# A change to a kernel

A Trainium2 kernel in Tile. Each change is traced through the code before it is run; then its result is given, and at the end why.

## The inputs

The reference program's inputs, by name, type and shape:

~~~text
x: float32 [16, 128, 256]
ctx_1024: float32 [16, 128, 256]
g_xattn: float32 [1]
g_ffn: float32 [1]
L0_xattn_wq: float32 [256, 256]
L0_xattn_bq: float32 [256]
L0_xattn_wk: float32 [256, 256]
L0_xattn_bk: float32 [256]
L0_xattn_wv: float32 [256, 256]
L0_xattn_bv: float32 [256]
L0_xattn_wo: float32 [256, 256]
L0_xattn_bo: float32 [256]
L0_ffn_ln_gamma: float32 [256]
L0_ffn_ln_beta: float32 [256]
L0_ffn_Wr: float32 [8, 256]
L0_ffn_W12: float32 [8, 2048, 256]
L0_ffn_W3: float32 [8, 256, 1024]
~~~

## The kernel

This version passes the check below.

~~~python
from contextlib import ExitStack
import concourse.bass as bass
import concourse.tile as tile
from concourse import mybir
from concourse.masks import make_identity
from concourse._compat import with_exitstack
F32 = mybir.dt.float32
BF16 = mybir.dt.bfloat16
I32 = mybir.dt.int32
AF = mybir.ActivationFunctionType
ALU = mybir.AluOpType
AX = mybir.AxisListType
PSUM = bass.MemoryType.PSUM
DRAM = bass.MemoryType.DRAM
P = 128
D = 256
DC = D // P
NB = 16
NT = NB * P
GB = 4
NG = NB // GB
GT = GB * P
H = 16
HD = D // H
NS = 4
E = 8
K = 2
FF = 1024
FC = FF // P
CAP = 640
CT = CAP // P
NA = E * CT
HALF = CAP // 2
LN_EPS = 1e-5
CLAMP = 10000.0
MASKED = -1e30
@with_exitstack
def flamingo_block(
    ctx: ExitStack,
    tc: tile.TileContext,
    x: bass.AP,
    ctxT: bass.AP,
    g_xattn: bass.AP,
    g_ffn: bass.AP,
    wqT: bass.AP,
    bq: bass.AP,
    wkT: bass.AP,
    bk: bass.AP,
    wvT: bass.AP,
    bv: bass.AP,
    woT: bass.AP,
    bo: bass.AP,
    gamma: bass.AP,
    beta: bass.AP,
    wrT: bass.AP,
    w12T: bass.AP,
    w3T: bass.AP,
    out: bass.AP,
):
    nc = tc.nc
    const = ctx.enter_context(tc.tile_pool(name="const", bufs=1))
    dram = ctx.enter_context(tc.tile_pool(name="dram", bufs=1, space=DRAM))
    wpool = ctx.enter_context(tc.tile_pool(name="wpool", bufs=2))
    xn_d = dram.tile([NT, D], F32, name="xn_d")
    y_d = dram.tile([E * CAP, D], F32, name="y_d")
    xs = []
    ctxs = []
    def load_group(g):
        xg = const.tile([P, GB, D], F32, name=f"x_{g}")
        nc.sync.dma_start(xg, x[g * GB : (g + 1) * GB].rearrange("b t d -> t b d"))
        xs.append(xg)
        cg = const.tile([P, DC, GT], F32, name=f"ctx_{g}")
        nc.sync.dma_start(
            cg, ctxT[:, g * GT : (g + 1) * GT].rearrange("(c p) t -> p c t", p=P)
        )
        ctxs.append(cg)
    def load_square(src, name):
        t = const.tile([P, DC, D], F32, name=name)
        nc.sync.dma_start(t, src.rearrange("(c p) o -> p c o", p=P))
        return t
    def load_col(src, name):
        t = const.tile([P, DC], F32, name=name)
        with nc.allow_non_contiguous_dma(reason="one bias per partition"):
            nc.scalar.dma_start(t, src.rearrange("(c p) -> p c", p=P))
        return t
    def load_row(src, name, n=D):
        t = const.tile([P, n], F32, name=name)
        nc.scalar.dma_start(t, src.partition_broadcast(P))
        return t
    load_group(0)
    wk_sb = load_square(wkT, "wk_sb")
    wq_sb = load_square(wqT, "wq_sb")
    wv_sb = load_square(wvT, "wv_sb")
    wo_sb = load_square(woT, "wo_sb")
    wr_sb = const.tile([P, DC, E], F32, name="wr_sb")
    nc.sync.dma_start(wr_sb, wrT.rearrange("(c p) e -> p c e", p=P))
    bk_sb = load_col(bk, "bk_sb")
    bq_sb = load_col(bq, "bq_sb")
    bv_sb = load_row(bv, "bv_sb")
    bo_sb = load_row(bo, "bo_sb")
    ga_sb = load_row(gamma, "ga_sb")
    be_sb = load_row(beta, "be_sb")
    gx_sb = load_row(g_xattn, "gx_sb", 1)
    gf_sb = load_row(g_ffn, "gf_sb", 1)
    for g in range(1, NG):
        load_group(g)
    def load_expert(e):
        w12 = wpool.tile([P, DC, 2 * FF], F32, tag="w12", name=f"w12_{e}")
        for c in range(DC):
            nc.sync.dma_start(w12[:, c, :], w12T[e, c * P : (c + 1) * P, :])
        w3 = wpool.tile([P, FC, D], F32, tag="w3", name=f"w3_{e}")
        nc.sync.dma_start(w3, w3T[e].rearrange("(c p) d -> p c d", p=P))
        return w12, w3
    weights = {0: load_expert(0), 1: load_expert(1)}
    ident = const.tile([P, P], F32, name="ident")
    make_identity(nc, ident)
    ident_b = const.tile([P, P], BF16, name="ident_b")
    nc.vector.tensor_copy(ident_b, ident)
    causal = const.tile([P, 4, P], BF16, name="causal")
    nc.gpsimd.memset(causal, 0.0)
    nc.gpsimd.affine_select(
        out=causal,
        in_=causal,
        compare_op=ALU.is_ge,
        fill=MASKED,
        base=0,
        pattern=[[0, 4], [-1, P]],
        channel_multiplier=1,
    )
    lower = const.tile([P, P], F32, name="lower")
    nc.gpsimd.memset(lower, 1.0)
    nc.gpsimd.affine_select(
        out=lower,
        in_=lower,
        compare_op=ALU.is_gt,
        fill=0.0,
        base=0,
        pattern=[[1, P]],
        channel_multiplier=-1,
    )
    ones = const.tile([P, P], F32, name="ones")
    nc.gpsimd.memset(ones, 1.0)
    iota_i = const.tile([P, P], I32, name="iota_i")
    nc.gpsimd.iota(iota_i, pattern=[[1, P]], base=0, channel_multiplier=0)
    iota_f = const.tile([P, P], F32, name="iota_f")
    nc.vector.tensor_copy(iota_f, iota_i)
    tok_i = const.tile([P, NB], I32, name="tok_i")
    nc.gpsimd.iota(tok_i, pattern=[[P, NB]], base=0, channel_multiplier=1)
    tok_f = const.tile([P, NB], F32, name="tok_f")
    nc.vector.tensor_copy(tok_f, tok_i)
    par = const.tile([P, 2], F32, name="par")
    idv = ident.rearrange("p (s a j) -> p s a j", s=NS, a=2)
    for a in range(2):
        nc.vector.tensor_reduce(par[:, a : a + 1], idv[:, :, a, :], AX.XY, ALU.add)
    minus_half = const.tile([P, GB], F32, name="minus_half")
    nc.gpsimd.memset(minus_half, -0.5)
    tgx = const.tile([P, 1], F32, name="tgx")
    nc.scalar.activation(tgx, gx_sb, AF.Tanh)
    tgf = const.tile([P, 1], F32, name="tgf")
    nc.scalar.activation(tgf, gf_sb, AF.Tanh)
    v_aug = const.tile([P, NB, H, HD + 1], F32, name="v_aug")
    nc.gpsimd.memset(v_aug[:, :, :, HD : HD + 1], 1.0)
    logits = const.tile([P, NB, E], F32, name="logits")
    tok_of = const.tile([P, NA], I32, name="tok_of")
    gidx = const.tile([P, K, NB], I32, name="gidx")
    wsel = const.tile([P, K, NB], F32, name="wsel")
    with tc.tile_pool(name="grp", bufs=2) as grp, tc.tile_pool(
        name="wk", bufs=3
    ) as wk, tc.tile_pool(name="small", bufs=4) as small, tc.tile_pool(
        name="ps_s", bufs=3, space=PSUM
    ) as ps_s, tc.tile_pool(name="ps_t", bufs=2, space=PSUM) as ps_t, tc.tile_pool(
        name="ps_o", bufs=1, space=PSUM
    ) as ps_o, tc.tile_pool(name="ps_m", bufs=2, space=PSUM) as ps_m:
        def norm_stats(src, n):
            st = small.tile([P, GB, 6], F32, tag="st", name="st")
            mv = small.tile([P, GB, 2], F32, tag="mv", name="mv")
            for i in range(n):
                nc.vector.bn_stats(st[:, i, :], src[:, i, :])
                nc.vector.bn_aggr(mv[:, i, :], st[:, i, :])
            ve = small.tile([P, GB], F32, tag="ve", name="ve")
            nc.vector.tensor_scalar(ve[:, :n], mv[:, :n, 1], LN_EPS, None, ALU.add)
            rs = small.tile([P, GB], F32, tag="rs", name="rs")
            nc.gpsimd.tensor_tensor(rs[:, :n], ve[:, :n], minus_half[:, :n], ALU.pow)
            return mv, rs
        def normalize(dst, src, mv, rs, i):
            nc.vector.tensor_scalar(
                dst, src, mv[:, i, 0:1], rs[:, i : i + 1], ALU.subtract, ALU.mult
            )
        for g in range(NG):
            xg = xs[g]
            cg = ctxs[g]
            keo = grp.tile([P, DC, GB, 2, P], F32, tag="keo", name=f"keo_{g}")
            for oc in range(DC):
                pk = ps_m.tile([P, GT], F32, tag="m", name=f"pk_{g}_{oc}")
                for c in range(DC):
                    nc.tensor.matmul(
                        pk,
                        lhsT=wk_sb[:, c, oc * P : (oc + 1) * P],
                        rhs=cg[:, c, :],
                        start=(c == 0),
                        stop=(c == DC - 1),
                    )
                for a in range(2):
                    nc.vector.tensor_scalar(
                        keo[:, oc, :, a, :],
                        pk.rearrange("p (b t) -> p b t", b=GB),
                        bk_sb[:, oc : oc + 1],
                        par[:, a : a + 1],
                        ALU.add,
                        ALU.mult,
                    )
            for b in range(GB):
                pv = ps_m.tile([P, D], F32, tag="m", name=f"pv_{g}_{b}")
                for c in range(DC):
                    nc.tensor.matmul(
                        pv,
                        lhsT=cg[:, c, b * P : (b + 1) * P],
                        rhs=wv_sb[:, c, :],
                        start=(c == 0),
                        stop=(c == DC - 1),
                    )
                nc.vector.tensor_tensor(
                    v_aug[:, g * GB + b, :, 0:HD],
                    pv.rearrange("p (h d) -> p h d", h=H),
                    bv_sb.rearrange("p (h d) -> p h d", h=H),
                    ALU.add,
                )
            mv, rs = norm_stats(xg, GB)
            xn = grp.tile([P, GB, D], F32, tag="xn", name=f"xn_{g}")
            for b in range(GB):
                normalize(xn[:, b, :], xg[:, b, :], mv, rs, b)
            xnT = grp.tile([P, DC, GT], F32, tag="xnT", name=f"xnT_{g}")
            for c in range(DC):
                pt = ps_m.tile([P, GT], F32, tag="m", name=f"pt_{g}_{c}")
                for b in range(GB):
                    nc.tensor.transpose(
                        pt[:, b * P : (b + 1) * P], xn[:, b, c * P : (c + 1) * P], ident
                    )
                nc.scalar.copy(xnT[:, c, :], pt)
            qT = grp.tile([P, DC, GT], F32, tag="qT", name=f"qT_{g}")
            for oc in range(DC):
                pq = ps_m.tile([P, GT], F32, tag="m", name=f"pq_{g}_{oc}")
                for c in range(DC):
                    nc.tensor.matmul(
                        pq,
                        lhsT=wq_sb[:, c, oc * P : (oc + 1) * P],
                        rhs=xnT[:, c, :],
                        start=(c == 0),
                        stop=(c == DC - 1),
                    )
                nc.vector.tensor_scalar(
                    qT[:, oc, :], pq, bq_sb[:, oc : oc + 1], HD**-0.5, ALU.add, ALU.mult
                )
            xn2 = grp.tile([P, GB, D], F32, tag="xn2", name=f"xn2_{g}")
            for b in range(GB):
                t = g * GB + b
                po = ps_o.tile([P, H, HD + 1], F32, tag="o", name=f"po_{t}")
                for s in range(NS):
                    rows = slice(32 * s, 32 * s + 32)
                    psc = ps_s.tile([P, 2 * DC, P], F32, tag="s", name=f"ps_{t}_{s}")
                    nc.tensor.matmul(psc, lhsT=ident_b, rhs=causal, start=True, stop=False)
                    for oc in range(DC):
                        nc.tensor.matmul(
                            psc[:, 2 * oc : 2 * oc + 2, :],
                            lhsT=qT[rows, oc, b * P : (b + 1) * P],
                            rhs=keo[rows, oc, b, :, :],
                            start=False,
                            stop=(oc == DC - 1),
                        )
                    mx = small.tile([P, 2 * DC], F32, tag="mx", name=f"mx_{t}_{s}")
                    nc.vector.tensor_reduce(mx, psc, AX.X, ALU.max)
                    pr = wk.tile([P, 2 * DC, P], F32, tag="pr", name=f"pr_{t}_{s}")
                    nc.vector.tensor_tensor(
                        pr, psc, mx.unsqueeze(2).to_broadcast([P, 2 * DC, P]), ALU.subtract
                    )
                    nc.scalar.activation(pr, pr, AF.Exp)
                    ppt = ps_t.tile([P, 2 * DC, P], F32, tag="t", name=f"pp_{t}_{s}")
                    for j in range(2 * DC):
                        nc.tensor.transpose(ppt[:, j, :], pr[:, j, :], ident)
                    prT = wk.tile([P, 2 * DC, P], F32, tag="prT", name=f"prT_{t}_{s}")
                    nc.scalar.copy(prT, ppt)
                    for j in range(2 * DC):
                        h = (j // 2) * (H // DC) + 2 * s + j % 2
                        nc.tensor.matmul(
                            po[:, h, :],
                            lhsT=prT[:, j, :],
                            rhs=v_aug[:, t, h, :],
                            start=True,
                            stop=True,
                        )
                rden = small.tile([P, H], F32, tag="rden", name=f"rden_{t}")
                nc.vector.reciprocal(rden, po[:, :, HD])
                o = wk.tile([P, H, HD], F32, tag="o", name=f"o_{t}")
                nc.vector.tensor_tensor(
                    o, po[:, :, 0:HD], rden.unsqueeze(2).to_broadcast([P, H, HD]), ALU.mult
                )
                of = o.rearrange("p h d -> p (h d)")
                pot = ps_m.tile([P, DC, P], F32, tag="m", name=f"pot_{t}")
                for c in range(DC):
                    nc.tensor.transpose(pot[:, c, :], of[:, c * P : (c + 1) * P], ident)
                oT = wk.tile([P, DC, P], F32, tag="oT", name=f"oT_{t}")
                nc.scalar.copy(oT, pot)
                pp = ps_m.tile([P, D], F32, tag="m", name=f"pp_{t}")
                for c in range(DC):
                    nc.tensor.matmul(
                        pp,
                        lhsT=oT[:, c, :],
                        rhs=wo_sb[:, c, :],
                        start=(c == 0),
                        stop=(c == DC - 1),
                    )
                att = wk.tile([P, D], F32, tag="att", name=f"att_{t}")
                nc.vector.tensor_tensor(att, pp, bo_sb, ALU.add)
                nc.vector.scalar_tensor_tensor(
                    xg[:, b, :], att, tgx[:, 0:1], xg[:, b, :], ALU.mult, ALU.add
                )
                x1 = xg[:, b : b + 1, :]
                mv, rs = norm_stats(x1, 1)
                hn = wk.tile([P, 1, D], F32, tag="hn", name=f"hn_{t}")
                normalize(hn[:, 0, :], xg[:, b, :], mv, rs, 0)
                mv, rs = norm_stats(hn, 1)
                h2 = wk.tile([P, D], F32, tag="h2", name=f"h2_{t}")
                normalize(h2, hn[:, 0, :], mv, rs, 0)
                nc.gpsimd.tensor_tensor(h2, h2, ga_sb, ALU.mult)
                nc.gpsimd.tensor_tensor(xn2[:, b, :], h2, be_sb, ALU.add)
                pxt = ps_m.tile([P, DC, P], F32, tag="m", name=f"pxt_{t}")
                for c in range(DC):
                    nc.tensor.transpose(
                        pxt[:, c, :], xn2[:, b, c * P : (c + 1) * P], ident
                    )
                x2T = wk.tile([P, DC, P], F32, tag="x2T", name=f"x2T_{t}")
                nc.scalar.copy(x2T, pxt)
                pl = ps_m.tile([P, E], F32, tag="m", name=f"pl_{t}")
                for c in range(DC):
                    nc.tensor.matmul(
                        pl,
                        lhsT=x2T[:, c, :],
                        rhs=wr_sb[:, c, :],
                        start=(c == 0),
                        stop=(c == DC - 1),
                    )
                nc.vector.tensor_scalar(
                    logits[:, t, :], pl, CLAMP, -CLAMP, ALU.min, ALU.max
                )
            nc.sync.dma_start(
                xn_d[g * GT : (g + 1) * GT, :].rearrange("(b t) d -> t b d", t=P), xn2
            )
        def rt(name, shape=(P, NB, E)):
            return small.tile(list(shape), F32, tag=name, name=name, bufs=1)
        def over_e(v):
            return v.unsqueeze(2).to_broadcast([P, NB, E])
        iota_e = iota_f[:, 0:E].unsqueeze(1).to_broadcast([P, NB, E])
        lmax = rt("lmax", (P, NB))
        nc.vector.tensor_reduce(lmax, logits, AX.X, ALU.max)
        z = rt("z")
        nc.vector.tensor_tensor(z, logits, over_e(lmax), ALU.subtract)
        probs = rt("probs")
        nc.scalar.activation(probs, z, AF.Exp)
        den = rt("den", (P, NB))
        nc.vector.tensor_reduce(den, probs, AX.X, ALU.add)
        nc.vector.tensor_scalar(den, den, 1e-12, None, ALU.add)
        nc.vector.reciprocal(den, den)
        nc.vector.tensor_tensor(probs, probs, over_e(den), ALU.mult)
        some = rt("some")
        nc.vector.tensor_scalar(some, probs, 0.0, None, ALU.is_gt)
        key = rt("key")
        nc.vector.tensor_tensor(key, z, some, ALU.mult)
        nc.vector.tensor_scalar(some, some, -1.0, 1e5, ALU.add, ALU.mult)
        nc.vector.tensor_tensor(key, key, some, ALU.add)
        onehot = []
        eidx = rt("eidx", (P, K, NB))
        for k in range(K):
            top = rt(f"top{k}", (P, NB))
            nc.vector.tensor_reduce(top, key, AX.X, ALU.max)
            cand = rt(f"cand{k}")
            nc.vector.tensor_tensor(cand, key, over_e(top), ALU.is_equal)
            nc.vector.tensor_scalar(cand, cand, -float(E), float(E), ALU.mult, ALU.add)
            nc.vector.tensor_tensor(cand, cand, iota_e, ALU.add)
            nc.vector.tensor_reduce(eidx[:, k, :], cand, AX.X, ALU.min)
            oh = rt(f"oh{k}")
            nc.vector.tensor_tensor(oh, iota_e, over_e(eidx[:, k, :]), ALU.is_equal)
            onehot.append(oh)
            if k + 1 < K:
                nc.vector.scalar_tensor_tensor(key, oh, -1e6, key, ALU.mult, ALU.add)
        used = rt("used")
        nc.vector.tensor_tensor(used, onehot[0], onehot[1], ALU.add)
        prank = ps_m.tile([P, NB, E], F32, tag="m", name="prank")
        nc.tensor.matmul(prank, lhsT=lower, rhs=used, start=True, stop=True)
        ptot = ps_m.tile([P, NB, E], F32, tag="m", name="ptot")
        nc.tensor.matmul(ptot, lhsT=ones, rhs=used, start=True, stop=True)
        base = rt("base")
        nc.vector.memset(base[:, 0, :], 0.0)
        for i in range(1, NB):
            nc.vector.tensor_tensor(
                base[:, i, :], ptot[:, i - 1, :], base[:, i - 1, :], ALU.add
            )
        rank_e = rt("rank_e")
        nc.vector.tensor_tensor(rank_e, prank, base, ALU.add)
        rank = rt("rank", (P, K, NB))
        tmp = rt("tmp")
        for k in range(K):
            nc.vector.tensor_tensor(tmp, onehot[k], rank_e, ALU.mult)
            nc.vector.tensor_reduce(rank[:, k, :], tmp, AX.X, ALU.add)
            nc.vector.tensor_tensor(tmp, onehot[k], probs, ALU.mult)
            nc.vector.tensor_reduce(wsel[:, k, :], tmp, AX.X, ALU.add)
        kept = rt("kept", (P, K, NB))
        nc.vector.tensor_scalar(kept, rank, float(CAP), None, ALU.is_lt)
        nc.vector.tensor_tensor(wsel, wsel, kept, ALU.mult)
        nc.vector.tensor_scalar(wsel, wsel, tgf[:, 0:1], None, ALU.mult)
        nc.vector.tensor_scalar(rank, rank, float(CAP - 1), None, ALU.min)
        gidx_f = rt("gidx_f", (P, K, NB))
        nc.vector.scalar_tensor_tensor(
            gidx_f, eidx, float(CAP), rank, ALU.mult, ALU.add
        )
        nc.vector.tensor_copy(gidx, gidx_f)
        quo = rt("quo", (P, K, NB))
        nc.vector.tensor_scalar(quo, rank, float(P), None, ALU.is_ge)
        for j in range(2, CT):
            nc.vector.scalar_tensor_tensor(
                quo, rank, float(P * j), quo, ALU.is_ge, ALU.add
            )
        slot_b = rt("slot_b", (P, K, NB))
        nc.vector.scalar_tensor_tensor(slot_b, quo, -float(P), rank, ALU.mult, ALU.add)
        slot_a = rt("slot_a", (P, K, NB))
        nc.vector.scalar_tensor_tensor(slot_a, eidx, float(CT), quo, ALU.mult, ALU.add)
        nc.vector.tensor_scalar(kept, kept, -1.0, -float(P), ALU.add, ALU.mult)
        nc.vector.tensor_tensor(slot_a, slot_a, kept, ALU.add)
        ptok = ps_m.tile([P, NA], F32, tag="m", name="ptok")
        for t in range(NB):
            for k in range(K):
                ohb = wk.tile([P, P], F32, tag="ohb", name=f"ohb_{t}_{k}")
                nc.vector.tensor_scalar(
                    ohb, iota_f, slot_b[:, k, t : t + 1], None, ALU.is_equal
                )
                oha = wk.tile([P, NA], F32, tag="oha", name=f"oha_{t}_{k}")
                nc.vector.tensor_scalar(
                    oha,
                    iota_f[:, 0:NA],
                    slot_a[:, k, t : t + 1],
                    tok_f[:, t : t + 1],
                    ALU.is_equal,
                    ALU.mult,
                )
                nc.tensor.matmul(
                    ptok,
                    lhsT=ohb,
                    rhs=oha,
                    start=(t == 0 and k == 0),
                    stop=(t == NB - 1 and k == K - 1),
                )
        nc.vector.tensor_copy(tok_of, ptok)
    with tc.tile_pool(name="ffn", bufs=2) as ffn, tc.tile_pool(
        name="gat", bufs=4
    ) as gat, tc.tile_pool(name="act", bufs=3) as act, tc.tile_pool(
        name="pf_t", bufs=2, space=PSUM
    ) as pf_t, tc.tile_pool(name="pf_g", bufs=2, space=PSUM) as pf_g, tc.tile_pool(
        name="pf_y", bufs=2, space=PSUM
    ) as pf_y:
        def gather_expert(e):
            bufT = ffn.tile([P, DC, CAP], F32, tag="bufT", name=f"bufT_{e}")
            for s in range(CT):
                a = e * CT + s
                xr = gat.tile([P, D], F32, tag="xr", name=f"xr_{a}")
                nc.gpsimd.indirect_dma_start(
                    out=xr,
                    out_offset=None,
                    in_=xn_d,
                    in_offset=bass.IndirectOffsetOnAxis(ap=tok_of[:, a : a + 1], axis=0),
                )
                pt = pf_t.tile([P, DC, P], F32, tag="t", name=f"pxr_{a}")
                for c in range(DC):
                    nc.tensor.transpose(pt[:, c, :], xr[:, c * P : (c + 1) * P], ident)
                nc.scalar.copy(bufT[:, :, s * P : (s + 1) * P], pt)
            return bufT
        bufT = gather_expert(0)
        for e in range(E):
            w12, w3 = weights.pop(e)
            hT = ffn.tile([P, FC, CAP], F32, tag="hT", name=f"hT_{e}")
            nxt = None
            for hf in range(2):
                cols = slice(hf * HALF, (hf + 1) * HALF)
                for f in range(FC):
                    pg = pf_g.tile([P, HALF], F32, tag="g", name=f"pg_{e}_{hf}_{f}")
                    pu = pf_g.tile([P, HALF], F32, tag="u", name=f"pu_{e}_{hf}_{f}")
                    for ps, f0 in ((pg, f * P), (pu, FF + f * P)):
                        for c in range(DC):
                            nc.tensor.matmul(
                                ps,
                                lhsT=w12[:, c, f0 : f0 + P],
                                rhs=bufT[:, c, cols],
                                start=(c == 0),
                                stop=(c == DC - 1),
                            )
                    sg = act.tile([P, HALF], F32, tag="sg", name=f"sg_{e}_{hf}_{f}")
                    nc.scalar.activation(sg, pg, AF.Silu)
                    nc.vector.tensor_tensor(hT[:, f, cols], pu, sg, ALU.mult)
                if hf == 0 and e + 1 < E:
                    nxt = gather_expert(e + 1)
            for s in range(CT):
                py = pf_y.tile([P, D], F32, tag="y", name=f"py_{e}_{s}")
                for f in range(FC):
                    nc.tensor.matmul(
                        py,
                        lhsT=hT[:, f, s * P : (s + 1) * P],
                        rhs=w3[:, f, :],
                        start=(f == 0),
                        stop=(f == FC - 1),
                    )
                ysb = act.tile([P, D], F32, tag="ysb", name=f"ysb_{e}_{s}")
                nc.vector.tensor_copy(ysb, py)
                r0 = e * CAP + s * P
                nc.sync.dma_start(y_d[r0 : r0 + P, :], ysb)
            if e + 2 < E:
                weights[e + 2] = load_expert(e + 2)
            bufT = nxt
        for t in range(NB):
            acc = xs[t // GB][:, t % GB, :]
            for k in range(K):
                yr = gat.tile([P, D], F32, tag=f"yr{k}", name=f"yr_{t}_{k}")
                nc.gpsimd.indirect_dma_start(
                    out=yr,
                    out_offset=None,
                    in_=y_d,
                    in_offset=bass.IndirectOffsetOnAxis(ap=gidx[:, k, t : t + 1], axis=0),
                )
                res = act.tile([P, D], F32, tag=f"res{k}", name=f"res_{t}_{k}")
                nc.vector.scalar_tensor_tensor(
                    res, yr, wsel[:, k, t : t + 1], acc, ALU.mult, ALU.add
                )
                acc = res
            nc.sync.dma_start(out[t], acc)
def _laid_out(inputs):
    import numpy as np
    a = {name: np.asarray(v) for name, v in inputs.items()}
    c = np.ascontiguousarray
    return [
        ("x", c(a["x"])),
        ("ctxT", c(a["ctx_1024"].reshape(NT, D).T)),
        ("g_xattn", c(a["g_xattn"])),
        ("g_ffn", c(a["g_ffn"])),
        ("wqT", c(a["L0_xattn_wq"].T)),
        ("bq", c(a["L0_xattn_bq"])),
        ("wkT", c(a["L0_xattn_wk"].T)),
        ("bk", c(a["L0_xattn_bk"])),
        ("wvT", c(a["L0_xattn_wv"].T)),
        ("bv", c(a["L0_xattn_bv"])),
        ("woT", c(a["L0_xattn_wo"].T)),
        ("bo", c(a["L0_xattn_bo"])),
        ("gamma", c(a["L0_ffn_ln_gamma"])),
        ("beta", c(a["L0_ffn_ln_beta"])),
        ("wrT", c(a["L0_ffn_Wr"].T)),
        ("w12T", c(a["L0_ffn_W12"].transpose(0, 2, 1))),
        ("w3T", c(a["L0_ffn_W3"].transpose(0, 2, 1))),
    ]
def kernel(**inputs):
    import concourse.bacc as _bacc
    import concourse.tile as _tile
    from concourse import mybir as _mybir
    from concourse.bass_utils import run_bass_kernel_spmd as _run
    nc = _bacc.Bacc("TRN2", target_bir_lowering=False, num_devices=1)
    arrays, args = {}, []
    for name, a in _laid_out(inputs):
        arrays[f"in_{name}_dram"] = a
        args.append(
            nc.dram_tensor(
                f"in_{name}_dram", a.shape, _mybir.dt.from_np(a.dtype), kind="ExternalInput"
            ).ap()
        )
    args.append(
        nc.dram_tensor("out_0_dram", (NB, P, D), _mybir.dt.float32, kind="ExternalOutput").ap()
    )
    with _tile.TileContext(nc) as tc:
        flamingo_block(tc, *args)
    r = _run(nc, [arrays], core_ids=[0])
    return r.results[0]["out_0_dram"]
~~~

## The check

Each version is built for the chip and then run in the instruction-level simulator with its race detector on. The run must end, and the outputs must be finite and agree with the reference within bounds. A version can fail by a data race, a semaphore race, a deadlock, NaN or inf, wrong values, a read of memory that it has not written, or a refusal by the build. The simulator fills memory that was never written with NaN and refuses most reads of bytes that still belong to an earlier tile. Tile gives a tile its slot at its first write; tiles of one tag take their slots in the order in which the code first writes them, while other ready work may be reordered; a deadlock over slots is found when the kernel is built.

## Change 1, to the kernel above

~~~diff
--- before.py
+++ after.py
@@ -11,6 +11,7 @@
 ALU = mybir.AluOpType
 AX = mybir.AxisListType
 PSUM = bass.MemoryType.PSUM
+PE = mybir.EngineType.PE
 DRAM = bass.MemoryType.DRAM
 P = 128
 D = 256
@@ -31,6 +32,8 @@
 CT = CAP // P
 NA = E * CT
 HALF = CAP // 2
+HP = P // 2
+NW = 4
 LN_EPS = 1e-5
 CLAMP = 10000.0
 MASKED = -1e30
@@ -116,6 +119,8 @@
     make_identity(nc, ident)
     ident_b = const.tile([P, P], BF16, name="ident_b")
     nc.vector.tensor_copy(ident_b, ident)
+    zeros_b = const.tile([P, D], BF16, name="zeros_b")
+    nc.gpsimd.memset(zeros_b, 0.0)
     causal = const.tile([P, 4, P], BF16, name="causal")
     nc.gpsimd.memset(causal, 0.0)
     nc.gpsimd.affine_select(
@@ -164,6 +169,7 @@
     tok_of = const.tile([P, NA], I32, name="tok_of")
     gidx = const.tile([P, K, NB], I32, name="gidx")
     wsel = const.tile([P, K, NB], F32, name="wsel")
+    width = const.tile([1, E], I32, name="width")
     with tc.tile_pool(name="grp", bufs=2) as grp, tc.tile_pool(
         name="wk", bufs=3
     ) as wk, tc.tile_pool(name="small", bufs=4) as small, tc.tile_pool(
@@ -394,6 +400,15 @@
             nc.vector.tensor_tensor(
                 base[:, i, :], ptot[:, i - 1, :], base[:, i - 1, :], ALU.add
             )
+        count = rt("count", (P, E))
+        nc.vector.tensor_tensor(count, ptot[:, NB - 1, :], base[:, NB - 1, :], ALU.add)
+        over = rt("over", (P, E))
+        nc.vector.tensor_scalar(over, count, float(2 * P), None, ALU.is_gt)
+        for j in range(3, CT):
+            nc.vector.scalar_tensor_tensor(
+                over, count, float(P * j), over, ALU.is_gt, ALU.add
+            )
+        nc.vector.tensor_copy(width, over[0:1, :])
         rank_e = rt("rank_e")
         nc.vector.tensor_tensor(rank_e, prank, base, ALU.add)
         rank = rt("rank", (P, K, NB))
@@ -453,11 +468,11 @@
         name="gat", bufs=4
     ) as gat, tc.tile_pool(name="act", bufs=3) as act, tc.tile_pool(
         name="pf_t", bufs=2, space=PSUM
-    ) as pf_t, tc.tile_pool(name="pf_g", bufs=2, space=PSUM) as pf_g, tc.tile_pool(
+    ) as pf_t, tc.tile_pool(name="pf_g", bufs=1, space=PSUM) as pf_g, tc.tile_pool(
         name="pf_y", bufs=2, space=PSUM
     ) as pf_y:
         def gather_expert(e):
-            bufT = ffn.tile([P, DC, CAP], F32, tag="bufT", name=f"bufT_{e}")
+            bufT = ffn.tile([P, DC, CT, 2, HP], F32, tag="bufT", name=f"bufT_{e}")
             for s in range(CT):
                 a = e * CT + s
                 xr = gat.tile([P, D], F32, tag="xr", name=f"xr_{a}")
@@ -470,42 +485,62 @@
                 pt = pf_t.tile([P, DC, P], F32, tag="t", name=f"pxr_{a}")
                 for c in range(DC):
                     nc.tensor.transpose(pt[:, c, :], xr[:, c * P : (c + 1) * P], ident)
-                nc.scalar.copy(bufT[:, :, s * P : (s + 1) * P], pt)
+                nc.scalar.copy(
+                    bufT[:, :, s, :, :], pt.rearrange("p c (h j) -> p c h j", h=2)
+                )
             return bufT
+        gates, ups = [], []
+        for i in range(2):
+            for tiles, tag in ((gates, "g"), (ups, "u")):
+                ps = pf_g.tile([P, CT, HP], F32, tag=f"{tag}{i}", name=f"p{tag}_{i}")
+                nc.vector.memset(ps, 0.0)
+                tiles.append(ps)
         bufT = gather_expert(0)
         for e in range(E):
             w12, w3 = weights.pop(e)
-            hT = ffn.tile([P, FC, CAP], F32, tag="hT", name=f"hT_{e}")
+            hT = ffn.tile([P, FC, CT, 2, HP], F32, tag="hT", name=f"hT_{e}")
+            nw = nc.tensor.value_load(width[0:1, e : e + 1], min_val=0, max_val=NW - 1)
             nxt = None
             for hf in range(2):
-                cols = slice(hf * HALF, (hf + 1) * HALF)
                 for f in range(FC):
-                    pg = pf_g.tile([P, HALF], F32, tag="g", name=f"pg_{e}_{hf}_{f}")
-                    pu = pf_g.tile([P, HALF], F32, tag="u", name=f"pu_{e}_{hf}_{f}")
-                    for ps, f0 in ((pg, f * P), (pu, FF + f * P)):
-                        for c in range(DC):
-                            nc.tensor.matmul(
-                                ps,
-                                lhsT=w12[:, c, f0 : f0 + P],
-                                rhs=bufT[:, c, cols],
-                                start=(c == 0),
-                                stop=(c == DC - 1),
-                            )
-                    sg = act.tile([P, HALF], F32, tag="sg", name=f"sg_{e}_{hf}_{f}")
+                    pg, pu = gates[f % 2], ups[f % 2]
+                    for case in tc.Switch({PE: nw}, NW):
+                        m = case + 2
+                        for ps, f0 in ((pg, f * P), (pu, FF + f * P)):
+                            for c in range(DC):
+                                nc.tensor.matmul(
+                                    ps[:, 0:m, :],
+                                    lhsT=w12[:, c, f0 : f0 + P],
+                                    rhs=bufT[:, c, 0:m, hf, :],
+                                    start=(c == 0),
+                                    stop=(c == DC - 1),
+                                )
+                    sg = act.tile([P, CT, HP], F32, tag="sg", name=f"sg_{e}_{hf}_{f}")
                     nc.scalar.activation(sg, pg, AF.Silu)
-                    nc.vector.tensor_tensor(hT[:, f, cols], pu, sg, ALU.mult)
+                    nc.vector.tensor_tensor(hT[:, f, :, hf, :], pu, sg, ALU.mult)
                 if hf == 0 and e + 1 < E:
                     nxt = gather_expert(e + 1)
             for s in range(CT):
                 py = pf_y.tile([P, D], F32, tag="y", name=f"py_{e}_{s}")
-                for f in range(FC):
-                    nc.tensor.matmul(
-                        py,
-                        lhsT=hT[:, f, s * P : (s + 1) * P],
-                        rhs=w3[:, f, :],
-                        start=(f == 0),
-                        stop=(f == FC - 1),
-                    )
+                def down():
+                    for f in range(FC):
+                        nc.tensor.matmul(
+                            py,
+                            lhsT=hT[:, f, s, :, :].rearrange("p h j -> p (h j)"),
+                            rhs=w3[:, f, :],
+                            start=(f == 0),
+                            stop=(f == FC - 1),
+                        )
+                if s < 2:
+                    down()
+                else:
+                    for case in tc.Switch({PE: nw}, NW):
+                        if s < case + 2:
+                            down()
+                        else:
+                            nc.tensor.matmul(
+                                py, lhsT=ident_b, rhs=zeros_b, start=True, stop=True
+                            )
                 ysb = act.tile([P, D], F32, tag="ysb", name=f"ysb_{e}_{s}")
                 nc.vector.tensor_copy(ysb, py)
                 r0 = e * CAP + s * P
~~~

### Trace

1. Hunks in order.
- New constants: `PE`, `HP = 64`, `NW = 4`.
- `zeros_b` [128, 256] bf16 in `const`, memset on GpSimd.
- `width` [1, 8] I32 in `const`.
- `count`, `over` [128, 8] in `small`; reads `ptot` (ps_m) and `base`; writes `width`.
- `pf_g` goes to `bufs=1`; `bufT` becomes [P, 2, 5, 2, 64].
- The `bufT` copy uses a rearranged `pt`; four PSUM tiles with tags g0, u0, g1, u1, [P, 5, 64] fp32, memset by VectorE; `hT` becomes [P, 8, 5, 2, 64]; `nw` loaded on PE; gate/up matmuls in `tc.Switch` writing `ps[:, 0:m, :]`; the down projection for s ≥ 2 in `tc.Switch`, with a zero matmul as the alternative.

2. PSUM space, second phase. `pf_t`: [P, 2, 128] fp32 = 1 KiB, padded to a bank, ×2 = 2 banks. `pf_g`: 4 tags × 1 buf, each 320 × 4 = 1280 B, = 4 banks. `pf_y`: 2 banks. Total 8 of 8, the same as before. SBUF grows by 512 B plus small tiles; `bufT`, `hT` and `sg` keep their byte counts (640, 640 and 320 columns).

3. `count` and `over`. `base[:, 15]` is the sum of `ptot[:, 0..14]`; adding `ptot[:, 15]` gives the total per expert, the same on every partition since `lhsT=ones`. One PSUM input and one SBUF input on VectorE is legal. `range(3, CT)` gives j = 3, 4, so `over = (count>256) + (count>384) + (count>512)`, in 0..3, which fits `max_val=NW - 1`. Count 256 gives m = 2 (ranks 0..255), 257 gives m = 3, 512 gives m = 4, 513 and above gives m = 5. Ranks are clamped to 639, so m·128 > every rank of that expert. The copy to I32 is of exact small integers.

4. Does the extra read of `ptot` tie up a slot? Tag "m" has 2 bufs: `prank`, `ptot`, then `ptok`. `ptok` needs one of the two slots, `prank`'s released by `rank_e` or `ptot`'s released by `count`; `count` needs only `ptot` and `base`, both written earlier in the code. No cycle forms.

5. `width` is written by `nc.vector.tensor_copy(width, over[0:1, :])` over all 8 columns, and lives in `const`, so it survives the closing of the first pools. `value_load` reads column e on PE later in the code. The builder code that orders a register load after that write is not printed.

6. Layout of halves. Before, half hf was slot columns 320·hf..320·hf+319. Now `bufT[:, c, s, h, j]` holds slot s·128 + h·64 + j, as `pt.rearrange("p c (h j) -> p c h j", h=2)` splits the 128 columns. Output and input are both [P, 2, 2, 64]; ScalarE reads PSUM and writes SBUF. The moving operand `bufT[:, c, 0:m, hf, :]` is [P, m, 64] with step 128 between tiles, and the output `ps[:, 0:m, :]` is m·64 ≤ 320 contiguous columns, inside one bank. `hT[:, f, :, hf, :]` puts column (s, j) back at s, hf, j, and `hT[:, f, s, :, :]` merged as (h j) is 128 contiguous columns for slot s·128 + 0..127. Row r of `py` is therefore slot s·128 + r, matching `r0 = e * CAP + s * P` and `gidx = eidx·640 + rank`.

7. Are unwritten PSUM bytes read? `activation(sg, pg, AF.Silu)` and the `pu` multiply read all 5 × 64 columns. For e = 0, hf = 0, f = 0 with m = 4, the matmuls write columns 0..255; columns 256..319 hold the 0.0 from `nc.vector.memset(ps, 0.0)` on the same tile, which stays allocated across all experts. For a later expert with m = 4 after one with m = 5, columns 256..319 hold the old finite values. The Trainium skill, PSUM — Partial Sum Buffer, states that a first matmul clears bits over the bank but leaves unwritten bytes with their old, readable data. The memset is a 4-byte write to PSUM from VectorE, which that page allows. So `hT` for s ≥ m is finite junk, written under its own name.

8. Accumulation. Each gate or up group is c = 0 with `start`, c = 1 without, over the same columns, and each tile owns its bank, so no other group clears its bits. A stale m = 5 region is overwritten by `start=(c == 0)` when next used.

9. Reuse of the four tiles. f = 0 uses g0/u0, f = 1 uses g1/u1, f = 2 returns to g0/u0; f = 7 to g1/u1, and the next half or expert starts at g0 again. The f = 2 matmul must follow the Silu read of g0 and the VectorE read of u0 from f = 0. These are write-after-read dependencies on one tile, which Tile tracks; the writer now sits inside a PE-only `Switch`. g is read only by ScalarE and u only by VectorE after the memset, so no bank has two readers. How Tile balances semaphore counts over the cases is not printed. All four cases issue 4 matmuls on the same tiles.

10. Down projection. s = 0, 1 always run `down()`. For s = 2: case 0 takes the zero matmul, cases 1..3 run `down()`. For s = 4 only case 3 does. The junk of step 7 is in tiles s ≥ m, exactly those replaced. The zero matmul has `ident_b` [128, 128] bf16 and `zeros_b` [128, 256] bf16, both written at the top, with output `py` [128, 256] fp32 fully written and `start=True`. Every row of `y_d` is written, so the gather never meets NaN. An empty slot within tiles s < m gathers token 0, finite and never indexed with nonzero weight.

11. Slots around the `Switch`. `py` for s = 2 is first written inside the block and needs the slot of s = 0, released by `tensor_copy(ysb, py)`, which precedes it in code and needs only an `act` slot freed by an earlier store. Cases differ in matmul count (8 against 1) and in whether `hT` and `w3` are read; the release of `w3` and `hT` must wait on the block either way. `load_expert(e + 2)` comes after the last such block, and `gather_expert(e + 1)` takes the `bufT` slot of e − 1, whose readers precede it. The printed lines give no circular wait.

12. Weighing. Indexing, thresholds, first writes and bank counts all close. What remains open is builder behaviour that is not printed: the PE-only `Switch`, a tile first written inside it, eight `value_load` registers and 152 switch blocks. The riskiest new access is the full-width read of `pg` and `pu` beyond m·64 columns, closed by `nc.vector.memset(ps, 0.0)` and by the zero matmul for s ≥ m. The version is expected to pass; a refusal by the build is the most likely alternative.

Verdict before the run: it passes the check (chance of passing: 66 in 100).

### Result

The version passed the check. It also gave the right result on a Trainium2 chip.

## Why change 1 passed

A near version read memory that it had not written, or went out of bounds:

~~~text
RuntimeError: Attempt to read data for psum tensor pg_0_0_0_2829 (id: 257) accessed memory that's potentially conflicting with
  - ps_15_1_2386 (line 266, id: 239)
~~~

From that version to this one:

~~~diff
--- before.py
+++ after.py
@@ -469,5 +469,5 @@
     ) as gat, tc.tile_pool(name="act", bufs=3) as act, tc.tile_pool(
         name="pf_t", bufs=2, space=PSUM
-    ) as pf_t, tc.tile_pool(name="pf_g", bufs=2, space=PSUM) as pf_g, tc.tile_pool(
+    ) as pf_t, tc.tile_pool(name="pf_g", bufs=1, space=PSUM) as pf_g, tc.tile_pool(
         name="pf_y", bufs=2, space=PSUM
     ) as pf_y:
@@ -490,4 +490,10 @@
                 )
             return bufT
+        gates, ups = [], []
+        for i in range(2):
+            for tiles, tag in ((gates, "g"), (ups, "u")):
+                ps = pf_g.tile([P, CT, HP], F32, tag=f"{tag}{i}", name=f"p{tag}_{i}")
+                nc.vector.memset(ps, 0.0)
+                tiles.append(ps)
         bufT = gather_expert(0)
         for e in range(E):
@@ -498,6 +504,5 @@
             for hf in range(2):
                 for f in range(FC):
-                    pg = pf_g.tile([P, CT, HP], F32, tag="g", name=f"pg_{e}_{hf}_{f}")
-                    pu = pf_g.tile([P, CT, HP], F32, tag="u", name=f"pu_{e}_{hf}_{f}")
+                    pg, pu = gates[f % 2], ups[f % 2]
                     for case in tc.Switch({PE: nw}, NW):
                         m = case + 2
~~~

The weakest place is the read of the gate and up tiles. The matmuls inside `tc.Switch` write only `ps[:, 0:m, :]`, m × 64 columns, while `nc.scalar.activation(sg, pg, AF.Silu)` and the multiply by `pu` read all 5 × 64 = 320. For m < 5 the tail is not written in that trip.

The near version took a fresh tile each trip, `pg = pf_g.tile([P, CT, HP], F32, tag="g", name=f"pg_{e}_{hf}_{f}")`, so the tail still belonged to the bank's earlier owner. The message names that pair: the read of `pg_0_0_0_2829` against `ps_15_1_2386`, a score tile from `ps_s`. The deciding rule is the check's: most reads of bytes that still belong to an earlier tile are refused, this one among them.

This version allocates four tiles once, writes each whole with `nc.vector.memset(ps, 0.0)` and reuses them through `pg, pu = gates[f % 2], ups[f % 2]`; `bufs=1` keeps the total at 2 + 4 + 2 = 8 banks. The Trainium skill, PSUM — Partial Sum Buffer, says a first matmul clears bits and leaves unwritten data readable, so the tail holds zeros or earlier products. Those columns reach only `hT` tiles s ≥ m, which the `zeros_b` matmul bypasses. The near version on a chip: not run.

The trace in hindsight. The forecast was right. Step 7 decided it, naming the full-width read and the memset that covers it; step 10 showed that the stale columns are never used. Steps 5, 9, 11 and 12 left doubts on builder code that is not printed: the order of `value_load` after the write of `width`, semaphores across the cases, `py` first written inside a `Switch`, and the 152 blocks (8 × 16 + 8 × 3). The build, the simulator run and the chip run settle these for the inputs used; which of the four cases were taken is not shown.

To carry over. When a change narrows a matmul's output at run time while ScalarE or VectorE still reads the full PSUM tile, check that the same tile, under its own name, was written whole before the first read, and that the stale columns are dropped downstream.
